# A change to a kernel

A Trainium2 kernel in Tile. Each change is traced through the code before it is run; then its result is given, and at the end why.

## The inputs

From the reference program:

~~~python
kernel_name = 'mk_xattn_seq_d2_seqx_r4_96f1b7'
~~~

The reference program's inputs, by name, type and shape:

~~~text
x: float32 [8, 256, 256]
ctx_1024: float32 [8, 256, 256]
L0_xattn_mmha_wq: float32 [256, 256]
L0_xattn_mmha_wq_b: float32 [256]
L0_xattn_mmha_wk: float32 [256, 256]
L0_xattn_mmha_wk_b: float32 [256]
L0_xattn_mmha_wv: float32 [256, 256]
L0_xattn_mmha_wv_b: float32 [256]
L0_xattn_mmha_wo: float32 [256, 256]
L0_xattn_mmha_wo_b: float32 [256]
L0_xattn_mha_wq: float32 [256, 256]
L0_xattn_mha_wq_b: float32 [256]
L0_xattn_mha_wk: float32 [256, 256]
L0_xattn_mha_wk_b: float32 [256]
L0_xattn_mha_wv: float32 [256, 256]
L0_xattn_mha_wv_b: float32 [256]
L0_xattn_mha_wo: float32 [256, 256]
L0_xattn_mha_wo_b: float32 [256]
L0_xattn_ln1_g: float32 [256]
L0_xattn_ln1_b: float32 [256]
L0_xattn_ln2_g: float32 [256]
L0_xattn_ln2_b: float32 [256]
L0_xattn_ln3_g: float32 [256]
L0_xattn_ln3_b: float32 [256]
L0_xattn_ffn_w1: float32 [256, 1024]
L0_xattn_ffn_b1: float32 [1024]
L0_xattn_ffn_w2: float32 [1024, 256]
L0_xattn_ffn_b2: float32 [256]
L1_xattn_sa_wq: float32 [256, 256]
L1_xattn_sa_bq: float32 [256]
L1_xattn_sa_wk: float32 [256, 256]
L1_xattn_sa_bk: float32 [256]
L1_xattn_sa_wv: float32 [256, 256]
L1_xattn_sa_bv: float32 [256]
L1_xattn_sa_wo: float32 [256, 256]
L1_xattn_sa_bo: float32 [256]
L1_xattn_ca_wq: float32 [256, 256]
L1_xattn_ca_bq: float32 [256]
L1_xattn_ca_wk: float32 [256, 256]
L1_xattn_ca_bk: float32 [256]
L1_xattn_ca_wv: float32 [256, 256]
L1_xattn_ca_bv: float32 [256]
L1_xattn_ca_wo: float32 [256, 256]
L1_xattn_ca_bo: float32 [256]
L1_xattn_ln1_g: float32 [256]
L1_xattn_ln1_b: float32 [256]
L1_xattn_ln2_g: float32 [256]
L1_xattn_ln2_b: float32 [256]
L1_xattn_ln3_g: float32 [256]
L1_xattn_ln3_b: float32 [256]
L1_xattn_router_w: float32 [256, 8]
L1_xattn_router_b: float32 [8]
L1_xattn_e_w1: float32 [8, 256, 1024]
L1_xattn_e_b1: float32 [8, 1024]
L1_xattn_e_w2: float32 [8, 1024, 256]
L1_xattn_e_b2: float32 [8, 256]
~~~

## The kernel

This version passes the check below. Parts that the changes do not touch are left out, as marked.

~~~python
from contextlib import ExitStack
import concourse.bass as bass
import concourse.tile as tile
from concourse import mybir
from concourse.bass import ts
from concourse.masks import make_causal_mask, make_identity
from concourse._compat import with_exitstack
FP = mybir.dt.float32
AF = mybir.ActivationFunctionType
ALU = mybir.AluOpType
AX = mybir.AxisListType
PSUM = bass.MemoryType.PSUM
P = 128
B, S, D = 8, 256, 256
H, DK = 16, 16
NT = S // P
NC = D // P
FF = 1024
NF = FF // P
NE = 8
TILES = B * NT
EPS = 1e-5
MASKED = -1e30
ISQ = 0.25
ATTN = [
# ... lines 26 to 30 left out
V_BQ, V_BK, V_BV = (0, 10, 12, 14), (2, 16, 18, 20), (8, 22, 24, 26)
V_LN, V_B1 = (4, 28, 32, 36, 40), 44
V_FIRST, V_ROWS = 10, 52
LNS = ["L0_xattn_ln1", "L0_xattn_ln2", "L0_xattn_ln3", "L1_xattn_ln1", "L1_xattn_ln2"]
SLOTS_OF = dict(
# ... lines 36 to 39 left out
CAP = B * S
SLOTS = 39 * P
MT = SLOTS // P
EARLY = 6
MA = min(15, -(-(EARLY * 2 * S - NE * (P - 1)) // P))
MB = MT - MA
ROW = D + 2 * NE
CLEAR = 12
EPS_US = 0.02
PAIR_US = 0.3
TURN_US = {"all": 0.1, "rows": 0.21, "columns": 0.145}
TABLE_US = 1.3
STEP = 0.28
class Value:
    def __init__(self, store, name, shape=None, dtype=FP):
        self.store, self.name, self.shape, self.dtype = store, name, shape, dtype
        self.writers, self.readers = [], []
        self.slot = self.tile = None
        self.left, self.free, self.at = 0, 0.0, 0.0
class Piece:
    __slots__ = "engine busy delay emit deps values half kind batch rank then waits ready done".split()
class Plan:
    def __init__(self, stores):
        self.stores = stores
        self.free = {k: [0.0] * n for k, (n, _) in stores.items()}
        self.pieces = []
        self.batch = 0
        self.under_way = None
    def put(self, value, slot, at):
        value.slot, value.free, value.at = slot, at, at
        self.free[value.store][slot] = None
        self.make(value)
        return value
    def make(self, v):
        if v.tile is None:
            v.tile = self.stores[v.store][1](v)
    def add(self, engine, busy, delay, emit, reads=(), writes=(), changes=(), half=None, deps=(), kind=None, rank=None):
        w = Piece()
        w.rank = rank
        w.engine, w.busy, w.delay, w.emit, w.half = engine, busy, delay, emit, half
        w.kind = kind or ("all" if half is None else "rows")
        need = list(deps)
        for v in reads:
            need += v.writers
        for v in changes:
            need += v.writers + v.readers
        for v in writes:
            need += v.readers
        for v in reads:
            v.readers.append(w)
        for v in (*writes, *changes):
            v.writers.append(w)
        w.values = list(dict.fromkeys([*reads, *writes, *changes]))
        if self.under_way is not None:
            w.values.append(self.under_way)
        for v in w.values:
            v.left += 1
        w.deps = list(dict.fromkeys(need))
        w.batch = self.batch
        w.then, w.waits, w.done = [], len(w.deps), None
        w.ready = max((v.at for v in w.values), default=0.0)
        for d in w.deps:
            d.then.append(w)
        self.pieces.append(w)
        return w
    def slots_at(self, pieces):
        need = {}
        for v in dict.fromkeys(v for w in pieces for v in w.values):
            if v.slot is None:
                need[v.store] = need.get(v.store, 0) + 1
        at = 0.0
        for store, n in need.items():
            free = sorted(x for x in self.free[store] if x is not None)
            if len(free) < n:
                return None
            at = max(at, free[n - 1])
        return at
# ... lines 117 to 134 left out
    def order(self):
        engines = dict.fromkeys(w.engine for w in self.pieces)
        of = {}
# ... lines 138 to 140 left out
        for b, pieces in of.items():
            for i, w in enumerate(pieces):
                w.rank = b * STEP + i / len(pieces)
        self.open = {e: [w for w in self.pieces if w.engine == e and not w.waits] for e in engines}
        idle = dict.fromkeys(engines, 0.0)
        kind = table = None
# ... lines 147 to 160 left out
            def partner(start, w):
                for at, o in sorted(can, key=lambda c: c[1].rank):
                    if o.half is not None and o.half != w.half and at <= start + PAIR_US:
                        both = self.slots_at([w, o])
                        if both is not None and both <= max(start, at) + 1e-9:
                            return max(start, at), o
                return None
            def rank(c):
                lone = e == "PE" and c[1].half is not None and partner(*c) is None
                return (lone, c[1].rank)
# ... lines 171 to 191 left out
    def issue(self):
        for group in self.order():
            for w in group:
                for v in w.values:
                    self.make(v)
            steps = [w.emit() for w in group]
            if group[0].half is not None:
                for parts in zip(*steps):
                    for part in parts:
                        for step in part:
                            step()
@with_exitstack
def decoder_layers(ctx: ExitStack, tc: tile.TileContext, a: dict, out: bass.AP):
    nc = tc.nc
    const = ctx.enter_context(tc.tile_pool(name="const", bufs=1))
    def ctile(name, shape):
        return const.tile(shape, FP, name=name, tag=name)
# ... lines 209 to 219 left out
    f1 = ctile("f1", [P, NC, FF])
    f2 = ctile("f2", [P, NF, D])
    vT = ctile("vT", [P, V_ROWS])
    eb2 = ctile("eb2", [NE, D])
    rw = ctile("rw", [P, NC, NE])
    rb = ctile("rb", [P, NE])
    b1v = ctile("b1v", [P, NF, NE])
    w1_rows = a["L1_xattn_e_w1"].rearrange("e (p c) f -> (e p) (c f)", c=NC)
    w2_rows = a["L1_xattn_e_w2"].rearrange("e (a p j) d -> (e a p) (j d)", p=P, j=2)
    def load_w1(w1, rows):
        nc.sync.dma_start(out=w1.rearrange("p c f -> p (c f)"), in_=w1_rows[rows, :])
    def load_w2(w2, rows):
        nc.sync.dma_start(
            out=w2.rearrange("p (a j) d -> p a (j d)", j=2),
            in_=w2_rows[rows, :].rearrange("(a p) x -> p a x", p=P),
        )
    scatters = []
    xs = tc.dram_tile([NE * CAP + P, ROW], FP, name="xs")
    ys = tc.dram_tile([SLOTS + 2 * B * S, D], FP, name="ys")
    def tb(name, *shape):
        return ctile(name, [P, *shape])
    def tt(o, x, y, op):
        nc.vector.tensor_tensor(o, x, y, op)
    def table_of(name, n):
        return tb("mine" + name, n, NE), const.tile(
            [P, n, 2], mybir.dt.int32, name="regs" + name, tag="regs" + name
        )
    mine_a, regs_a = table_of("_a", MA)
    mine_b, regs_b = table_of("_b", MB)
    taken = tb("taken", NE)
    t_after, t_more = tb("after", max(MA, MB), NE), tb("more", NE, CAP // P)
    t_cum, t_where = tb("cum", NE, NE), tb("where", max(MA, MB), 2)
    begin, end, tiles = tb("begin", NE), tb("end", NE), tb("tiles", NE)
    t_late, t_row, t_gap = (tb(n, max(MA, MB)) for n in ("late", "row", "gap"))
    def slot_table(tokens, early):
        n = MA if early else MB
        mine, regs = (mine_a, regs_a) if early else (mine_b, regs_b)
        after, where = t_after[:, 0:n, :], t_where[:, 0:n, :]
        late, row, gap = t_late[:, 0:n], t_row[:, 0:n], t_gap[:, 0:n]
        no = tile_no[:, 0:n, :]
        def over_n(t):
            return t.unsqueeze(1).to_broadcast([P, n, NE])
        def tiles_of():
            count = tokens().unsqueeze(2).to_broadcast([P, NE, CAP // P])
            tt(t_more, count, steps[1] if early else steps[0], ALU.is_ge if early else ALU.is_gt)
            nc.vector.tensor_reduce(tiles, t_more, AX.X, ALU.add)
            if not early:
                tt(tiles, tiles, taken, ALU.subtract)
            tt(t_cum, upto, tiles.unsqueeze(1).to_broadcast([P, NE, NE]), ALU.mult)
            nc.vector.tensor_reduce(end, t_cum, AX.X, ALU.add)
            tt(begin, end, tiles, ALU.subtract)
        def mine_of():
            tt(mine, no, over_n(begin), ALU.is_ge)
            tt(after, no, over_n(end), ALU.is_ge)
            if not early:
                nc.vector.tensor_scalar(late, no[:, :, 0], end[:, NE - 1 : NE], None, ALU.is_ge)
                nc.vector.memset(after[:, :, NE - 1 : NE], 0.0)
            tt(mine, mine, after, ALU.subtract)
        def where_of():
            tt(after, mine, over_n(e_row), ALU.mult)
            nc.vector.tensor_reduce(where[:, :, 0], after, AX.X, ALU.add)
            if early:
                nc.vector.tensor_scalar(end, end, float(MA), None, ALU.min)
                nc.vector.scalar_tensor_tensor(taken, begin, float(MA), end, ALU.min, ALU.subtract)
                nc.vector.tensor_scalar(taken, taken, -1.0, None, ALU.mult)
            else:
                tt(begin, begin, taken, ALU.subtract)
            nc.vector.scalar_tensor_tensor(begin, begin, -float(P), cap_row, ALU.mult, ALU.add)
            tt(after, mine, over_n(begin), ALU.mult)
        def regs_of():
            nc.vector.tensor_reduce(row, after, AX.X, ALU.add)
            to = where[:, :, 1] if early else row
            nc.vector.scalar_tensor_tensor(to, no[:, :, 0], float(P), row, ALU.mult, ALU.add)
            if not early:
                nc.vector.tensor_scalar(gap, row, -1.0, float(NE * CAP), ALU.mult, ALU.add)
                tt(gap, gap, late, ALU.mult)
                tt(where[:, :, 1], row, gap, ALU.add)
            nc.vector.tensor_copy(regs, where)
        return [(1.4, tiles_of), (1.2, mine_of), (1.4, where_of), (1.0, regs_of)]
    def row_begins(regs, i):
        return nc.sync.value_load(regs[0:1, i, 1:2], min_val=0, max_val=NE * CAP)
    def expert_row(regs, i):
        return nc.sync.value_load(regs[0:1, i, 0:1], min_val=0, max_val=(NE - 1) * P)
    def turn_rows(xp, xg):
        xgc = xg[:, 0:D].rearrange("s (p c) -> s c p", c=NC)
        for c in range(NC):
            nc.tensor.transpose(xp[:, c, :], xgc[:, c, :], ident)
    def biases_of(bsel, b1, mine):
        tt(bsel, b1v, mine.unsqueeze(1).to_broadcast([P, NF, NE]), ALU.mult)
        nc.vector.tensor_reduce(b1, bsel, AX.X, ALU.add)
    def rows_of(sel, gt, to, xg, mine, own):
        tt(
            sel,
            xg[:, D:].rearrange("p (k e) -> p k e", e=NE),
            mine.unsqueeze(1).to_broadcast([P, 2, NE]),
            ALU.mult,
        )
        nc.vector.tensor_reduce(gt, sel, AX.X, ALU.add)
        nc.vector.tensor_scalar(to, gt[:, 1:2], own, None, ALU.max)
    def hidden(hp, half, w1, xT):
        cols = w1.rearrange("p c (a q j) -> p c a j q", q=P, j=2)
        for fi in range(NF // 2):
            f = half * (NF // 2) + fi
            for c in range(NC):
                nc.tensor.matmul(
                    hp[:, fi, :],
                    lhsT=cols[:, c, f // 2, f % 2, :],
                    rhs=xT[:, c, :],
                    start=(c == 0),
                    stop=(c == NC - 1),
                )
    def gelu(h, hp, half, b1):
        for fi in range(NF // 2):
            f = half * (NF // 2) + fi
            nc.scalar.activation(h[:, f, :], hp[:, fi, :], AF.Gelu, bias=b1[:, f : f + 1])
    def outputs(yp, h, w2, part=range(NF)):
        for f in part:
            nc.tensor.matmul(yp, lhsT=h[:, f, :], rhs=w2[:, f, :], start=(f == 0), stop=(f == NF - 1))
    adds = []
    def add_rows(to, yo):
        ins = nc.gpsimd.indirect_dma_start(
            out=ys[:, :],
            out_offset=bass.IndirectOffsetOnAxis(ap=to, axis=0),
            in_=yo,
            in_offset=None,
            compute_op=ALU.add,
        )
        tc.declare_no_dep(ins.ins, group="outputs", reason="no two slots of tokens share a row")
        tc.add_to_no_dep_group("outputs", ins.ins)
        adds.append(ins.ins)
    def after_all(ins, writes, reason):
        for w in writes:
            tc.add_manual_dep(
                ins.ins,
                w.name,
                mybir.DependencyInfo(mybir.DependencyClass.Sync, mybir.DependencyReason.DATA),
                reason=reason,
            )
    def over_tiles(row, n):
        return row.unsqueeze(1).to_broadcast([P, n, D])
    with ExitStack() as st:
        wpool = st.enter_context(tc.tile_pool(name="wpool", bufs=1))
        stage = st.enter_context(tc.tile_pool(name="stage", bufs=1))
        work = st.enter_context(tc.tile_pool(name="work", bufs=1))
        psum = st.enter_context(tc.tile_pool(name="psum", bufs=1, space=PSUM))
        def wtile(name, shape):
            return wpool.tile(shape, FP, name=name, tag=name)
        def bank_tile(slot, shape, name):
            return psum.tile(shape, FP, name=name, tag=f"bank{slot}")
        def slot_tile(v):
            return work.tile(v.shape, v.dtype, name=v.name, tag=f"{v.store}{v.slot}")
        aw01 = wtile("aw01", [P, 2, 4, NC, D])
        f_sp = wtile("f_sp", [P, NF, S])
        flat = [aw01[:, i].rearrange("p k c d -> p (k c d)") for i in range(2)]
        ew1 = [f1, flat[0].rearrange("p (c f) -> p c f", c=NC)]
        ew2 = [f2, flat[1].rearrange("p (f d) -> p f d", f=NF)]
        eh = [f_sp[:, 4 * n : 4 * n + 4, :].rearrange("p a (b s) -> p (a b) s", s=P) for n in range(2)]
        m_sp = [wtile(f"m_sp{n}", [P, NT, P]) for n in range(SLOTS_OF["m"])]
        v_sp = [wtile(f"v_sp{n}", [P, NT, H, 32]) for n in range(SLOTS_OF["v"])]
        make = {k: slot_tile for k in SLOTS_OF}
        make["bank"] = lambda v: bank_tile(v.slot, v.shape, v.name)
        make["m"] = lambda v: m_sp[v.slot]
        make["v"] = lambda v: v_sp[v.slot]
# ... lines 383 to 388 left out
        KB_US = 240.0
        given = {}
        def load(name, kb, rank, emit, value=None, engine="SP", reads=()):
            if value is None:
                value = given[name] = Value("given", name)
            busy = kb / KB_US if engine == "SP" else 0.5
            plan.add(engine, busy, 2.0, emit, reads, [value], rank=rank)
            return value
        nc.gpsimd.memset(warm, 0.0)
        nc.scalar.copy(warm, warm)
        vrows = stage.tile([V_FIRST, P], FP, name="vrows", tag="vrows")
        vrows2 = stage.tile([V_ROWS - V_FIRST, P], FP, name="vrows2", tag="vrows2")
        def vector_rows(at, n, name):
            t, at = (vrows, at) if at < V_FIRST else (vrows2, at - V_FIRST)
            nc.scalar.dma_start(out=t[at : at + n, :], in_=a[name].rearrange("(c p) -> c p", p=P))
        def ln_vectors(i):
            vector_rows(V_LN[i], NC, LNS[i] + "_g")
            vector_rows(V_LN[i] + 2, NC, LNS[i] + "_b")
# ... lines 407 to 411 left out
        late_rows = [(lambda at=at, n=n, name=name: vector_rows(at, n, name)) for at, n, name in [
            *((V_BK[i], NC, ATTN[i][3]) for i in range(1, 4)),
            *((V_BQ[i], NC, ATTN[i][1]) for i in range(1, 4)),
            *((V_BV[i], NC, ATTN[i][5]) for i in range(1, 4)),
            *((V_LN[i] + 2 * n, NC, LNS[i] + ("_g", "_b")[n]) for i in range(1, len(LNS)) for n in range(2)),
            (V_B1, NF, "L0_xattn_ffn_b1"),
        ]]
        for row in late_rows:
            load("vectors", 0, 0.06, row, given.get("vectors"), "ACT", [given["first rows"]])
        rows32 = ident.rearrange("p (j r) -> p j r", r=32)
        qmask = wtile("qmask", [P, 2, 1])
# ... lines 423 to 430 left out
        def key_biases(i):
            for s in range(2):
                nc.vector.tensor_scalar(
                    kbias[:, s, i, :],
                    vT[:, V_BK[i] : V_BK[i] + NC],
                    kmask[:, s : s + 1],
                    one[:, s : s + 1],
                    ALU.mult,
                    ALU.add,
                )
# ... lines 441 to 443 left out
        def load_weights(i, k, rank):
            name = ATTN[i][dict(q=0, k=2, v=4, o=6)[k]]
            t = aw[i][k] = aw01[:, i, "kqvo".index(k)] if i < 2 else wtile(f"w{k}{i}", [P, NC, D])
            src = a[name].rearrange("(c p) d -> p c d", p=P)
            load(f"w{k}{i}", 256, rank, lambda: nc.sync.dma_start(out=t, in_=src))
        def load_row(pool, name, rank, given_as):
            t = pool.tile([P, D], FP, name="r_" + name, tag="r_" + name)
            src = a[name].partition_broadcast(P)
            load(given_as, 128, rank, lambda: nc.sync.dma_start(out=t, in_=src))
            return t
        def load_x(store, name, src, b, rank):
            v = Value(store, f"{name}_{b}", [P, NT, D])
            return load(None, 256, rank, lambda: nc.sync.dma_start(out=v.tile, in_=src[b]), v)
        def load_bias(i, rank):
            aw[i]["bo"] = load_row(wpool, ATTN[i][7], rank, f"bo{i}")
# ... lines 459 to 463 left out
        held = {0: [first_use["ew1", 1]], 1: [first_use["ew2", 1]], 2: [], 3: []}
# ... lines 465 to 477 left out
        for i in (1, 2, 3):
# ... lines 479 to 482 left out
            if i == 1:
                src = a["L0_xattn_ffn_w1"].rearrange("(c p) f -> p c f", p=P)
                load("f1", 1024, 0.45, lambda src=src: nc.sync.dma_start(out=f1, in_=src))
                src2 = a["L0_xattn_ffn_w2"].rearrange("(f p) d -> p f d", p=P)
                load("f2", 1024, 0.45, lambda src=src2: nc.sync.dma_start(out=f2, in_=src))
# ... lines 488 to 493 left out
        erows = stage.tile([4 * NE, 2 * P], FP, name="erows", tag="erows")
# ... lines 495 to 499 left out
        ):
            load("rows", 32, 0.8, lambda t=t, src=src: nc.sync.dma_start(out=t, in_=src), given.get("rows"))
        def fill(dst, row, needs):
            blocks = dst.rearrange("(n p) r -> p n r", p=P)
            n = blocks.shape[1]
# ... lines 505 to 530 left out
        def later(us, emit):
            plan.add("POOL", us, 0.1, emit, changes=[routing], rank=0.1)
        def numbers(name, shape, pattern, base=0, mult=0):
            t = const.tile(shape, FP, name=name, tag=name)
# ... lines 535 to 545 left out
        def count(name, shape, pattern):
            return numbers(name, [P, *shape], pattern)
# ... lines 548 to 553 left out
        before = ctile("before", [P, P])
# ... lines 555 to 566 left out
        empty = stage.tile([P, ROW], FP, name="empty", tag="empty")
# ... lines 568 to 581 left out
        hot_sum = [const.tile([P, NT + 1, NE], FP, name=f"hs{b}", tag=f"hs{b}") for b in range(B)]
        later(0.1, lambda: nc.gpsimd.memset(hot_sum[0][:, 0, :], 0.0))
        add = plan.add
        def bank(name, *shape):
            return Value("bank", name, [P, *shape])
        def pe(n, emit, reads, writes, columns=256, passes=2, **kw):
            busy = n * passes * columns / 256 * 0.2145
            return add("PE", busy, 0.25, emit, reads, writes, **kw)
        def dve(columns, emit, reads=(), writes=(), changes=(), **kw):
            return add("DVE", 0.07 + columns * 0.00104, 0.15, emit, reads, writes, changes, **kw)
        def act(columns, emit, reads=(), writes=(), changes=(), more=0.0, **kw):
            busy = 0.07 + more + columns * 0.00082
            return add("ACT", busy, 0.2, emit, reads, writes, changes, **kw)
        def pool(columns, emit, reads=(), writes=(), changes=(), **kw):
            busy = 0.1 + columns * 0.00228
            return add("POOL", busy, 0.1, emit, reads, writes, changes, **kw)
        def transposed(x, ln=None):
            ps, xT = bank("tps", NC, S), Value("hT", "hT", [P, NC, S])
            def turn():
                for t in range(NT):
                    for c in range(NC):
                        nc.tensor.transpose(
                            ps.tile[:, c, ts(t, P)], x.tile[:, t, ts(c, P)], ident
                        )
# ... lines 606 to 609 left out
            def scaled(c):
                g, b = V_LN[ln] + c, V_LN[ln] + 2 + c
                nc.scalar.activation(
                    xT.tile[:, c, :],
                    ps.tile[:, c, :],
                    AF.Identity,
                    bias=vT[:, b : b + 1],
                    scale=vT[:, g : g + 1],
                )
# ... lines 619 to 621 left out
        def matmuls(ps, pairs):
            for n, (lhsT, rhs) in enumerate(pairs):
                nc.tensor.matmul(ps, lhsT=lhsT, rhs=rhs, start=(n == 0), stop=(n == len(pairs) - 1))
        def attention(i, hT, kvT, xb, causal, y):
# ... lines 626 to 634 left out
                def keys(s):
                    nc.scalar.activation(
                        k[c].tile[:, s, :],
                        ps.tile,
                        AF.Identity,
                        bias=kbias[:, s, i, c : c + 1],
                        scale=kmask[:, s : s + 1],
                    )
# ... lines 643 to 679 left out
            def rows(j, s, n):
                return slice(32 * j, 32 * j + (32 if s else n))
            def steps(sc, lhsT, rhs, at):
                def step(s, n):
                    nc.tensor.matmul(
                        sc[n].tile[:, at(s), :], lhsT=lhsT(s, n), rhs=rhs(s, n), start=True, stop=True
                    )
                return [[lambda s=s, n=n: step(s, n) for n in range(2)] for s in range(2)]
# ... lines 688 to 692 left out
                        def lhsT(s, n, half=half, qc=qc):
                            return q[c].tile[rows(2 * half + n, s, DK), s, ts(qc, P)]
                        def rhs(s, n, half=half, keys=keys):
                            return k[c].tile[rows(2 * half + n, s, DK), s, 0:keys]
# ... lines 697 to 730 left out
            def subtract(c):
                ps = bank("m_ps", S)
                def turn():
                    for qc in range(NT):
                        nc.tensor.transpose(ps.tile[:, ts(qc, P)], m[c].tile[:, qc, :], ident)
                pe(2, turn, [m[c]], [ps], P, 1)
                def less():
                    for s in range(2):
                        t = q[c].tile[:, s, :]
                        nc.vector.scalar_tensor_tensor(
                            t, ps.tile, one[:, s : s + 1], t, ALU.mult, ALU.add
                        )
                dve(2 * S + 220, less, [ps], changes=[q[c]])
            def weights(c):
                p = Value("p", "p", [P, NT, 4, 2, S])
                for kc in range(NT):
                    q0 = P if causal and kc else 0
                    for half in range(2):
                        sc = [bank("sc", 2, S - q0) for _ in range(2)]
                        def lhsT(s, n, half=half, kc=kc):
                            return k[c].tile[rows(2 * half + n, s, DK + 1), s, ts(kc, P)]
                        def rhs(s, n, half=half, q0=q0):
                            return q[c].tile[rows(2 * half + n, s, DK + 1), s, q0:S]
                        pe(
                            4,
                            lambda sc=sc, lhsT=lhsT, rhs=rhs: steps(sc, lhsT, rhs, lambda s: s),
                            [q[c], k[c]],
                            [*sc, p],
                            (S - q0) / 2,
                            half=half,
                        )
                        def exp(n, half=half, kc=kc, q0=q0, sc=sc):
                            nc.scalar.activation(
                                p.tile[:, kc, 2 * half + n, :, q0:S], sc[n].tile, AF.Exp, scale=ISQ
                            )
                        for n in range(2):
                            act(2 * (S - q0), lambda n=n, exp=exp: exp(n), [sc[n]], [p], kind="exp")
                        def keep_causal(half=half, kc=kc, q0=q0):
                            t = p.tile[:, kc, 2 * half : 2 * half + 2, :, q0 : q0 + P]
                            t = t.rearrange("p j s q -> p (j s) q")
                            nc.gpsimd.affine_select(
                                out=t,
                                in_=t,
                                compare_op=ALU.is_ge,
                                fill=0.0,
                                base=0,
                                pattern=[[0, 4], [1, P]],
                                channel_multiplier=-1,
                            )
                        if causal:
                            pool(330, keep_causal, changes=[p])
                return p
            def product(c, p):
                ps, osum = bank("o_ps", 2, S), Value("osum", "osum", [P, 2, S])
                def product():
                    for s in range(2):
                        for kc in range(NT):
                            q0 = P if causal and kc else 0
                            for j in range(4):
                                nc.tensor.matmul(
                                    ps.tile[32 * j : 32 * j + 32, s, q0:S],
                                    lhsT=v.tile[:, kc, 8 * c + 2 * j + s, :],
                                    rhs=p.tile[:, kc, j, s, q0:S],
                                    start=(kc == 0),
                                    stop=(kc == NT - 1),
                                )
# ... lines 797 to 802 left out
                def turn():
                    for qc in range(NT):
                        for s in range(2):
                            nc.tensor.transpose(
                                ps.tile[:, qc, s, :], osum.tile[:, s, ts(qc, P)], ident
                            )
                pe(4, turn, [osum], [ps], P, 1)
                def divide():
                    t = ps.tile.rearrange("p t s (j r) -> p (t s j) r", r=32)
                    nc.vector.reciprocal(r.tile, t[:, :, DK : DK + 1])
                    for qc in range(NT):
                        nc.vector.tensor_tensor(
                            o.tile[:, qc, :].rearrange("p (j s d) -> p s j d", s=2, d=DK),
                            ps.tile[:, qc].rearrange("p s (j r) -> p s j r", r=32)[:, :, :, 0:DK],
                            r.tile[:, 8 * qc : 8 * qc + 8, :]
                            .rearrange("p (s j) x -> p s j x", s=2)
                            .to_broadcast([P, 2, 4, DK]),
                            ALU.mult,
                        )
                dve(S + 300, divide, [ps], [o, r])
                back = bank("oT_ps", S)
                def turn_back():
                    for t in range(NT):
                        nc.tensor.transpose(back.tile[:, ts(t, P)], o.tile[:, t, :], ident)
# ... lines 827 to 861 left out
        def turned_vectors(name, rows, at, layers):
            n = rows.shape[0]
            ps, turned = Value("bank", "vps", [P, n]), Value("given", name)
            pe(1, lambda: nc.tensor.transpose(ps.tile, rows, ident[:n, :n]), [given[name]], [ps], P, 1)
            dve(20, lambda: nc.vector.tensor_copy(vT[:, at : at + n], ps.tile), [ps], [turned])
            given[name] = turned
            for i in layers:
                dve(150, lambda i=i: key_biases(i), [turned], [given.setdefault(f"kb{i}", Value("given", f"kb{i}"))])
        def expert_biases():
            ps = bank("eps", 2, 4 * NE)
            def turn():
                for j in range(2):
                    nc.tensor.transpose(
                        ps.tile[:, j, :],
                        erows.rearrange("r (p j) -> r j p", j=2)[:, j, :],
                        ident[: 4 * NE, : 4 * NE],
                    )
            pe(1, turn, [given["rows"]], [ps], P, 1)
            def copy():
                for j in range(2):
                    nc.vector.tensor_copy(
                        b1v.rearrange("p (a j) e -> p j e a", j=2)[:, j],
                        ps.tile[:, j, :].rearrange("p (e a) -> p e a", a=4),
                    )
# ... lines 886 to 892 left out
            def widen():
                at = V_BV[i]
                row = vT[:, at : at + NC].unsqueeze(2)
                nc.vector.tensor_copy(wide.tile, row.to_broadcast([P, NC, P]))
# ... lines 897 to 916 left out
        def new_x(name):
            return Value("x", name, [P, NT, D])
        def plus_row(x, row, deps=(), row_is=None):
            xb = Value("xb", "xb", [P, NT, D])
            pool(
                NT * D,
                lambda: nc.gpsimd.tensor_tensor(xb.tile, x.tile, over_tiles(row, NT), ALU.add),
                [x, given[row_is]] if row_is else [x],
                [xb],
                deps=deps,
            )
            return xb
# ... lines 929 to 949 left out
            def stats(t):
                nc.vector.bn_stats(st.tile[:, t, 0:6], x.tile[:, t, :])
                nc.vector.bn_aggr(st.tile[:, t, 6:8], st.tile[:, t, 0:6])
            def apply(t):
                nc.vector.tensor_scalar(
                    hn.tile[:, t, :],
                    x.tile[:, t, :],
                    st.tile[:, t, 6:7],
                    st.tile[:, t, 8:9],
                    ALU.subtract,
                    ALU.mult,
                )
# ... lines 962 to 981 left out
            def relu(n, ps):
                at = V_B1 + n
                bias = vT[:, at : at + 1]
                if n % 2:
                    nc.vector.tensor_scalar(f.tile[:, n, :], ps.tile, bias, 0.0, ALU.add, ALU.max)
                else:
                    nc.scalar.activation(f.tile[:, n, :], ps.tile, AF.Relu, bias=bias)
# ... lines 989 to 1019 left out
        def route(b, xT, rows):
            logits = bank("lg_ps", NT, NE)
            def score():
                for t in range(NT):
                    matmuls(
                        logits.tile[:, t, :],
                        [(xT.tile[:, c, ts(t, P)], rw[:, c, :]) for c in range(NC)],
                    )
# ... lines 1028 to 1030 left out
            def field(name):
                if name in names:
                    return rt.tile[:, :, NE * names.index(name) : NE * names.index(name) + NE]
                if name in ("hot", "picked"):
                    at = 5 * NE + (name == "picked") * 2 * NE
                    return rt.tile[:, :, at : at + 2 * NE].rearrange("p t (k e) -> p t k e", e=NE)
                at = 9 * NE + ["top", "m0", "m1", "at", "", "g", ""].index(name)
                n = 2 if name in ("at", "g") else 1
                return rt.tile[:, :, at : at + n]
            def wide(t):
                return t.to_broadcast([P, NT, NE])
            def over(t):
                return t.unsqueeze(1).to_broadcast([P, NT, NE])
            def tt(o, x, y, op):
                return dve(
                    16, lambda: nc.vector.tensor_tensor(o(), x(), y(), op), changes=[rt]
                )
            def F(name):
                return lambda: field(name)
            def W(name):
                return lambda: wide(field(name))
            def reduce(o, x, op):
                dve(
                    16, lambda: nc.vector.tensor_reduce(field(o), x(), AX.X, op), changes=[rt]
                )
            def hot(n):
                return lambda: field("hot")[:, :, n, :]
# ... lines 1058 to 1064 left out
            tt(F("pw"), F("pw"), W("top"), ALU.subtract)
            act(16, lambda: nc.scalar.activation(field("pw"), field("pw"), AF.Exp), changes=[rt], kind="exp")
            reduce("top", F("pw"), ALU.add)
            dve(16, lambda: nc.vector.reciprocal(field("top"), field("top")), changes=[rt])
            tt(F("pw"), F("pw"), W("top"), ALU.mult)
            def pick(p, n):
                m = f"m{n}"
                reduce(m, F(p), ALU.max)
                tt(F("key"), F(p), W(m), ALU.is_equal)
                tt(F("key"), F("key"), lambda: over(rev), ALU.mult)
                reduce("top", F("key"), ALU.max)
                tt(hot(n), F("key"), W("top"), ALU.is_equal)
# ... lines 1077 to 1104 left out
            def count():
                matmuls(rank.tile, [(before, field("both")), (ones, hs[:, 0:NT, :])])
# ... lines 1107 to 1109 left out
                lambda: nc.vector.tensor_tensor(field("slot"), rank.tile, over(first_slot), ALU.add),
# ... lines 1111 to 1119 left out
            reduce("at", F("picked"), ALU.add)
            to = Value("to", "to", [P, NT, 2], mybir.dt.uint32)
            dve(16, lambda: nc.vector.tensor_copy(to.tile, field("at")), [rt], [to])
            def g(n):
                return lambda: field("g")[:, :, n : n + 1]
            tt(g(1), F("m1"), F("m0"), ALU.subtract)
            act(16, lambda: nc.scalar.activation(g(1)(), g(1)(), AF.Exp), changes=[rt], kind="exp")
            dve(
                16,
# ... lines 1129 to 1161 left out
            def scatter(t, n):
                ins = nc.gpsimd.indirect_dma_start(
                    out=xs[:, :],
                    out_offset=bass.IndirectOffsetOnAxis(ap=to.tile[:, t, n : n + 1], axis=0),
                    in_=rows.tile[:, t, :],
                    in_offset=None,
                )
                tc.declare_no_dep(ins.ins, group="rows", reason="no two tokens share a slot")
                tc.add_to_no_dep_group("rows", ins.ins)
                scatters.append(ins.ins)
                nc.gpsimd.memset(between, 0.0)
            for t in range(NT):
                for n in range(2):
                    add("POOL", 1.0, 2.0, lambda t=t, n=n: scatter(t, n), [rows, to], kind="scatter")
            cps = Value("bank", "cT_ps", [NE, NT, P])
            combT = Value("combT", "combT", [NE, NT, P])
            def turn():
                for t in range(NT):
                    nc.tensor.transpose(cps.tile[:, t, :], comb()[:, t, :], ident)
            pe(2, turn, [rows], [cps], P, 1)
            dve(2 * P, lambda: nc.vector.tensor_copy(combT.tile, cps.tile), [cps], [combT])
            ps = bank("b2_ps", NT, D)
            def biases():
                for t in range(NT):
                    matmuls(ps.tile[:, t, :], [(combT.tile[:, t, :], eb2)])
            pe(2, biases, [combT], [ps])
            y = Value("y", "y", [P, NT, D])
            dve(
                NT * D,
                lambda: nc.vector.tensor_tensor(y.tile, ps.tile, rows.tile[:, :, 0:D], ALU.add),
                [ps, rows],
                [y],
            )
            to_y = ys[SLOTS + b * S : SLOTS + (b + 1) * S, :].rearrange("(t p) d -> p t d", p=P)
            add("SP", 0.1, 3.0, lambda: nc.sync.dma_start(out=to_y, in_=y.tile), [y], kind="x rows")
            return row_done
        turned_vectors("first rows", vrows, 0, [0])
        routed = []
        table = {}
        def count_tiles(b, last, early):
            ps = bank("n_ps", NE)
            hs = hot_sum[b][:, NT, :]
            pe(
                1,
                lambda: nc.tensor.matmul(ps.tile, lhsT=ones, rhs=hs, start=True, stop=True),
                [given["routing"]],
                [ps],
                16,
                deps=routed,
            )
            last = [last, *table.values()]
            for us, part in slot_table(lambda: ps.tile, early):
                last = [add("DVE", us, 0.1, part, [ps], deps=last)]
            table[early] = last[0]
        def early_tile(i):
            rank = 10.0 + i
            xg, xT = Value("xin", "e_xg", [P, ROW]), Value("cin", "e_xT", [P, NC, P])
            w1, w2, h = Value("ew1", "e_w1"), Value("ew2", "e_w2"), Value("eh", "e_h")
            sm, to = Value("es", "e_small", [P, 90]), Value("to", "e_to", [P, 1], mybir.dt.uint32)
            yo = Value("y", "e_yo", [P, D])
            needs = [table[True]]
            def load_rows():
                ins = nc.sync.dma_start(out=xg.tile, in_=xs[bass.ds(row_begins(regs_a, i), P), :])
                if i == 0:
                    after_all(ins, scatters, "rows of the early batches")
            add("SP", 3.5, 2.0, lambda: load_w1(w1.tile, bass.ds(expert_row(regs_a, i), P)), [], [w1], deps=needs, rank=rank)
            add("SP", 0.8, 2.0, load_rows, [], [xg], deps=[*needs, *early_scatters, *early_loads], rank=rank)
            add(
                "SP",
                3.5,
                2.0,
                lambda: load_w2(w2.tile, bass.ds(expert_row(regs_a, i) * 4, 4 * P)),
                [],
                [w2],
                deps=needs,
                rank=rank,
# ... lines 1238 to 1242 left out
            def field(a, *shape):
                n = 1
                for k in shape:
                    n *= k
                t = sm.tile[:, a : a + n]
                return t.rearrange("p (a b) -> p a b", b=shape[-1]) if len(shape) > 1 else t
            b1 = lambda: field(64, NF)
            gt = lambda: field(88, 2)
            mine = mine_a[:, i, :]
            dve(200, lambda: biases_of(field(0, NF, NE), b1(), mine), [given["b1v"]], [sm], deps=needs, rank=rank)
            dve(
                200,
                lambda: rows_of(field(72, 2, NE), gt(), to.tile, xg.tile, mine, own_row[:, i : i + 1]),
                [xg],
                [to],
                changes=[sm],
                rank=rank,
            )
            hp = [bank("e_hp", NF // 2, P) for _ in range(2)]
            for half in range(2):
                pe(
                    8,
                    lambda half=half: hidden(hp[half].tile, half, w1.tile, xT.tile),
                    [w1, xT],
                    [hp[half]],
                    140,
                    rank=rank,
                )
            for half in range(2):
                add(
# ... lines 1273 to 1277 left out
                    [h],
                    kind="gelu",
                    rank=rank,
                )
            yp = bank("e_yp", D)
            for half in range(2):
                part = range(half * NF // 2, (half + 1) * NF // 2)
                pe(
                    NF // 2,
                    lambda part=part: outputs(yp.tile, h.tile, w2.tile, part),
                    [h, w2],
                    [yp] if half == 0 else [],
                    changes=[yp] if half else [],
                    rank=rank,
                )
            dve(
                D,
                lambda: nc.vector.tensor_scalar(yo.tile, yp.tile, gt()[:, 0:1], None, ALU.mult),
                [yp, sm],
                [yo],
                rank=-1.0,
            )
            def add_out():
                add_rows(to.tile, yo.tile)
                nc.gpsimd.memset(between, 0.0)
            add("POOL", 1.6, 4.0, add_out, [yo, to], deps=[w for w in plan.pieces if w.kind == "x rows" and w.batch < EARLY], rank=rank)
        early_loads = []
        for b in range(B):
# ... lines 1306 to 1314 left out
                    def turn(cin=cin, cps=cps):
                        for t in range(NT):
                            for c in range(NC):
                                nc.tensor.transpose(
                                    cps.tile[:, c, ts(t, P)], cin.tile[:, t, ts(c, P)], ident
                                )
# ... lines 1321 to 1331 left out
            x = new_x("x4")
            attention(2, hT, hT, xb, True, x)
            hn = normal(x)
            xb = Value("xb", "xb", [P, NT, D])
            gain_and_bias(hn, xb, 1, deps=folded(3))
            hT = transposed(hn, 3)
            x = new_x("x6")
            attention(3, hT, cT, xb, False, x)
            hn = normal(x)
            rows = Value("rows", "rows", [P, NT, ROW])
            gain_and_bias(hn, rows, 2, slice(0, D))
            last = route(b, transposed(hn, 4), rows)
            done = last
            if b == 0:
                expert_biases()
            if b == EARLY - 1:
                early_scatters = [w for w in plan.pieces if w.kind == "scatter"]
                count_tiles(b, last, True)
            if b == B - 1:
                count_tiles(b, last, False)
        plan.under_way = None
        for i in range(MA):
            early_tile(i)
        with tc.manual_schedule():
            plan.issue()
    small = ctx.enter_context(tc.tile_pool(name="small", bufs=10))
    slots = ctx.enter_context(tc.tile_pool(name="slots", bufs=4))
    moe_w = ctx.enter_context(tc.tile_pool(name="moe_w", bufs=4))
    fin = ctx.enter_context(tc.tile_pool(name="fin", bufs=2))
    with ExitStack() as st:
        ps_x = st.enter_context(tc.tile_pool(name="ps_x", bufs=2, space=PSUM))
        ps_h = st.enter_context(tc.tile_pool(name="ps_h", bufs=4, space=PSUM))
        ps_y = st.enter_context(tc.tile_pool(name="ps_y", bufs=2, space=PSUM))
        def fetch(i):
            er = expert_row(regs_b, i)
            w1 = moe_w.tile([P, NC, FF], FP, name="w1", tag="w1")
            load_w1(w1, bass.ds(er, P))
            sr = row_begins(regs_b, i)
            xg = slots.tile([P, ROW], FP, name="xg", tag="xg")
            ins = nc.sync.dma_start(out=xg, in_=xs[bass.ds(sr, P), :])
            if i == 0:
                after_all(ins, scatters, "rows of all tokens")
            w2 = moe_w.tile([P, NF, D], FP, name="w2", tag="w2")
            load_w2(w2, bass.ds(er * 4, 4 * P))
            xp = ps_x.tile([P, NC, P], FP, name="xp", tag="x")
            turn_rows(xp, xg)
            xT = slots.tile([P, NC, P], FP, name="xT", tag="xT")
            nc.vector.tensor_copy(xT, xp)
            bsel = small.tile([P, NF, NE], FP, name="bsel", tag="bsel")
            b1 = small.tile([P, NF], FP, name="b1", tag="b1")
            biases_of(bsel, b1, mine_b[:, i, :])
            sel = small.tile([P, 2, NE], FP, name="sel", tag="sel")
            gt = small.tile([P, 2], FP, name="gt", tag="gt")
            to = small.tile([P, 1], mybir.dt.uint32, name="to_y", tag="to_y")
            rows_of(sel, gt, to, xg, mine_b[:, i, :], own_row[:, i : i + 1])
            return w1, w2, xT, b1, gt, to
        def first(t):
            w1, w2, xT, b1, gt, to = t
            h = slots.tile([P, NF, P], FP, name="h", tag="h")
            for half in range(2):
                hp = ps_h.tile([P, NF // 2, P], FP, name="hp", tag="h")
                hidden(hp, half, w1, xT)
                gelu(h, hp, half, b1)
            return h
        def second(t, h):
            w1, w2, xT, b1, gt, to = t
            yp = ps_y.tile([P, D], FP, name="yp", tag="y")
            outputs(yp, h, w2)
            yo = small.tile([P, D], FP, name="yo", tag="yo")
            nc.vector.tensor_scalar(yo, yp, gt[:, 0:1], None, ALU.mult)
            add_rows(to, yo)
        with tc.manual_schedule(engines={mybir.EngineType.PE}):
            ahead = [fetch(0)]
            last = None
            for i in range(MB):
                t = ahead.pop(0)
                h = first(t)
                for n in (1, 2):
                    if i + n < MB and len(ahead) < n:
                        ahead.append(fetch(i + n))
                if last is not None:
                    second(*last)
                last = (t, h)
            second(*last)
    QT, NQ = 4, TILES // 4
    HT = QT // 2
    def rows_by_four(t):
        return t.rearrange("(q p t) d -> q p t d", p=P, t=QT)
    ys_rows = [rows_by_four(ys[SLOTS + n * B * S : SLOTS + (n + 1) * B * S, :]) for n in range(2)]
    out_by_four = rows_by_four(out_rows)
    def fin_tiles(name, *shape):
        return [fin.tile([P, QT, *shape], FP, name=name, tag=name, bufs=NQ) for _ in range(NQ)]
    ps_f = ctx.enter_context(tc.tile_pool(name="ps_f", bufs=2 * NQ, space=PSUM))
    y, y2, o = fin_tiles("y_fin", D), fin_tiles("y2_fin", D), fin_tiles("o_fin", D)
    st, mv, rs = fin_tiles("f_st", 6), fin_tiles("f_mv", 2), fin_tiles("f_rs", 2)
    halves = [slice(0, HT), slice(HT, QT)]
    sums = {}
    def both(q):
        for n in range(2):
            ps = sums[q, n] = ps_f.tile([P, HT, D], FP, name="both", tag="both")
            for t in range(HT):
                pairs = [(ident, x[q][:, HT * n + t, :]) for x in (y, y2)]
                for k, (lhsT, rhs) in enumerate(pairs):
                    nc.tensor.matmul(ps[:, t, :], lhsT=lhsT, rhs=rhs, start=(k == 0), stop=(k == 1))
    def row(q, t):
        return sums[q, t // HT][:, t % HT, :]
    def stats(q, tiles):
        for t in tiles:
            nc.vector.bn_stats(st[q][:, t, :], row(q, t))
    def measure(q):
        for t in range(QT):
            nc.vector.bn_aggr(mv[q][:, t, :], st[q][:, t, :])
        nc.vector.tensor_scalar(rs[q][:, :, 0], mv[q][:, :, 1], EPS, None, ALU.add)
        nc.gpsimd.tensor_tensor(rs[q][:, :, 0], rs[q][:, :, 0], nhalf4, ALU.pow)
    def normal_of(q):
        nc.vector.scalar_tensor_tensor(
            rs[q][:, :, 1], mv[q][:, :, 0], -1.0, rs[q][:, :, 0], ALU.mult, ALU.mult
        )
        for t in range(QT):
            nc.scalar.activation(
                o[q][:, t, :],
                row(q, t),
                AF.Identity,
                bias=rs[q][:, t, 1:2],
                scale=rs[q][:, t, 0:1],
            )
    def gain(q, part):
        t = o[q][:, part, :]
        to = out_by_four[q][:, part, :]
        tt(t, t, over_tiles(ln_rows[3, "g"], HT), ALU.mult)
        if q < last:
            nc.gpsimd.dma_start(out=to, in_=t, accum_op=ALU.add)
        else:
            tt(t, t, over_tiles(ln_rows[3, "b"], HT), ALU.add)
            nc.sync.dma_start(out=to, in_=t)
    for q in range(NQ):
        for queue, t, src in ((nc.sync, y, ys_rows[0]), (nc.scalar, y2, ys_rows[1])):
            for n, part in enumerate(halves if q == 0 else [slice(0, QT)]):
                ins = queue.dma_start(out=t[q][:, part, :], in_=src[q][:, part, :])
                if q == 0 and n == 0:
                    after_all(ins, adds, "rows of all experts")
    last = NQ - 1
    with tc.manual_schedule():
        for q in range(NQ):
            both(q)
# ... lines 1477 to 1487 left out
def kernel(**inputs):
# ... lines 1489 to 1493 left out
    for name, value in inputs.items():
        v = _np.ascontiguousarray(value)
        arrays[f"in_{name}"] = v
        args[name] = nc.dram_tensor(
            f"in_{name}", v.shape, mybir.dt.from_np(v.dtype), kind="ExternalInput"
        ).ap()
    out = nc.dram_tensor("out_0", (B, S, D), FP, kind="ExternalOutput").ap()
    with tile.TileContext(nc) as tc:
        decoder_layers(tc, args, out)
    r = _run(nc, [arrays], core_ids=[0])
    return r.results[0]["out_0"]
~~~

## The check

Each version is built for the chip and then run in the instruction-level simulator with its race detector on. The run must end, and the outputs must be finite and agree with the reference within bounds. A version can fail by a data race, a semaphore race, a deadlock, NaN or inf, wrong values, a read of memory that it has not written, or a refusal by the build. The simulator fills memory that was never written with NaN and refuses most reads of bytes that still belong to an earlier tile. Tile gives a tile its slot at its first write; tiles of one tag take their slots in the order in which the code first writes them, while other ready work may be reordered; a deadlock over slots is found when the kernel is built.

## Change 1, to the kernel above

~~~diff
--- before.py
+++ after.py
@@ -335,8 +335,8 @@
     def outputs(yp, h, w2, part=range(NF)):
         for f in part:
             nc.tensor.matmul(yp, lhsT=h[:, f, :], rhs=w2[:, f, :], start=(f == 0), stop=(f == NF - 1))
-    adds = []
-    def add_rows(to, yo):
+    adds, late_rows_of_x = [], []
+    def add_rows(to, yo, behind=()):
         ins = nc.gpsimd.indirect_dma_start(
             out=ys[:, :],
             out_offset=bass.IndirectOffsetOnAxis(ap=to, axis=0),
@@ -346,6 +346,7 @@
         )
         tc.declare_no_dep(ins.ins, group="outputs", reason="no two slots of tokens share a row")
         tc.add_to_no_dep_group("outputs", ins.ins)
+        after_all(ins, behind, "the rows of x that are added to")
         adds.append(ins.ins)
     def after_all(ins, writes, reason):
         for w in writes:
@@ -1193,7 +1194,13 @@
                 [y],
             )
             to_y = ys[SLOTS + b * S : SLOTS + (b + 1) * S, :].rearrange("(t p) d -> p t d", p=P)
-            add("SP", 0.1, 3.0, lambda: nc.sync.dma_start(out=to_y, in_=y.tile), [y], kind="x rows")
+            def x_rows():
+                ins = nc.sync.dma_start(out=to_y, in_=y.tile)
+                if b >= EARLY:
+                    tc.declare_no_dep(ins.ins, group="outputs", reason="no early tile has a row of these")
+                    tc.add_to_no_dep_group("outputs", ins.ins)
+                    late_rows_of_x.append(ins.ins)
+            add("SP", 0.1, 3.0, x_rows, [y], kind="x rows")
             return row_done
         turned_vectors("first rows", vrows, 0, [0])
         routed = []
@@ -1362,17 +1369,22 @@
         ps_x = st.enter_context(tc.tile_pool(name="ps_x", bufs=2, space=PSUM))
         ps_h = st.enter_context(tc.tile_pool(name="ps_h", bufs=4, space=PSUM))
         ps_y = st.enter_context(tc.tile_pool(name="ps_y", bufs=2, space=PSUM))
-        def fetch(i):
+        def weights(i):
             er = expert_row(regs_b, i)
             w1 = moe_w.tile([P, NC, FF], FP, name="w1", tag="w1")
             load_w1(w1, bass.ds(er, P))
+            w2 = moe_w.tile([P, NF, D], FP, name="w2", tag="w2")
+            load_w2(w2, bass.ds(er * 4, 4 * P))
+            return w1, w2
+        def fetch(i):
+            w1, w2 = loaded.pop()
+            if i + 1 < MB:
+                loaded.append(weights(i + 1))
             sr = row_begins(regs_b, i)
             xg = slots.tile([P, ROW], FP, name="xg", tag="xg")
             ins = nc.sync.dma_start(out=xg, in_=xs[bass.ds(sr, P), :])
             if i == 0:
                 after_all(ins, scatters, "rows of all tokens")
-            w2 = moe_w.tile([P, NF, D], FP, name="w2", tag="w2")
-            load_w2(w2, bass.ds(er * 4, 4 * P))
             xp = ps_x.tile([P, NC, P], FP, name="xp", tag="x")
             turn_rows(xp, xg)
             xT = slots.tile([P, NC, P], FP, name="xT", tag="xT")
@@ -1399,8 +1411,9 @@
             outputs(yp, h, w2)
             yo = small.tile([P, D], FP, name="yo", tag="yo")
             nc.vector.tensor_scalar(yo, yp, gt[:, 0:1], None, ALU.mult)
-            add_rows(to, yo)
-        with tc.manual_schedule(engines={mybir.EngineType.PE}):
+            add_rows(to, yo, late_rows_of_x)
+        with tc.manual_schedule(engines={mybir.EngineType.PE, mybir.EngineType.SP}):
+            loaded = [weights(0)]
             ahead = [fetch(0)]
             last = None
             for i in range(MB):
~~~

### Trace

1. The diff, hunk by hunk.
- Hunk 1: `adds, late_rows_of_x = [], []`, and `add_rows(to, yo, behind=())` gains a parameter. It touches the scatter-add into DRAM `ys`.
- Hunk 2: `after_all(ins, behind, ...)` runs inside `add_rows`, adding Sync edges from the add to the writes in `behind`, if any are passed.
- Hunk 3: the `y` to `ys` store becomes `x_rows`. For `b >= EARLY` (6 and 7) it joins the no-dep group "outputs" and is recorded in `late_rows_of_x`.
- Hunk 4: a new `weights(i)` allocates and loads `w1` and `w2` (pool `moe_w`, tags "w1" and "w2", `bufs=4`). `fetch(i)` pops one pair from `loaded` and calls `weights(i + 1)` before it loads `xg`.
- Hunk 5: `add_rows(to, yo, late_rows_of_x)` in `second`; `manual_schedule` now also covers SP; `loaded = [weights(0)]` comes before `fetch(0)`.

2. Names. Does `add_rows` call `after_all` before it exists? `def after_all` stands just below it in the same function, and the first call comes from `plan.issue()` or `second`, both later. `loaded` is bound before `fetch(0)`. `weights(c)` in `attention` is local to that function. In `x_rows`, `b` is the parameter of `route(b, xT, rows)`, so each closure keeps its own batch although it is emitted late. `y` and `to_y` are also local to `route`. All names resolve.

3. No-dep group. `x_rows` of batches 6 and 7 writes `ys` rows SLOTS + 1536 up to SLOTS + 2047. Which adds could meet these bytes unordered? Early tiles are scheduled within `plan`; `count_tiles(b, last, True)` is called at `b == EARLY - 1`, and `early_tile` reads `xs` rows after `early_scatters`, which are the scatter pieces of batches 0 to 5. The table compares the count by `ALU.is_ge if early`, so it counts only full tiles. Their destination rows therefore belong to tokens of batches 0 to 5, or to `own_row` for a slot not theirs. The late `x_rows` lie in other token rows. Whether `own_row` lies below SLOTS is in unseen lines, but `SLOTS` rows are placed ahead of the token rows in `ys`.

4. Late adds. `second` passes `late_rows_of_x`. By then `plan.issue()` has ended, so the list holds two instructions, those of batches 6 and 7. `after_all` gives each late add a Sync edge to both. `x_rows` of batches 0 to 5 stay outside the group and are tracked normally. The Trainium skill (DMA: Bandwidth & Descriptors) says an accumulate beside another write of the same bytes must wait for that DMA's semaphore; these edges give that wait. The final reads of `ys` by `y` are not in the group, so the stores remain tracked against them. No fault is found here.

5. Trip count. `EARLY * 2 * S` = 3072; less 8 * 127 = 1016 gives 2056; divided by 128 and rounded up it is 17; `min(15, 17)` = 15, so MA = 15. MT = 39, so MB = 24. The loop runs i = 0 to 23.

6. The list `loaded`. `weights(0)` fills it; `fetch(0)` pops pair 0 and appends pair 1; `fetch(k)` pops pair k and appends pair k+1; `fetch(23)` pops pair 23 and appends nothing, because `i + 1 < MB` fails. Each tile gets its own expert's weights, and `pop` never meets an empty list. Values and indices agree.

7. Slots of tag "w2", with four available. By hand:
- `weights(0)`: w2(0), slot 1.
- `fetch(0)`: w2(1), slot 2.
- i = 0: `t` is tile 0 and `first(0)` runs. For n = 1, `len(ahead)` = 0 < 1, so `fetch(1)` allocates w2(2), slot 3. For n = 2, `len(ahead)` = 1 < 2, so `fetch(2)` allocates w2(3), slot 4. `last` is None, so no `second` runs; then `last` = tile 0.
- i = 1: `t` is tile 1, `ahead` = [2], and `first(1)` runs. For n = 1, 1 < 1 is false. For n = 2, 1 < 2 is true, so `fetch(3)` calls `weights(4)`, the fifth w2.
- Only after that does `second(*last)` run `outputs(yp, h, w2)` for tile 0, the only reader of w2(0).
So w2(4) needs the slot of w2(0), whose reader comes later in the code.

8. Is w1 in the same state? w1(4) needs the slot of w1(0). Its readers are the `hidden` matmuls in `first(0)`, already placed on PE ahead of `fetch(3)`. That load can go.

9. Can the engines get past the w2(4) load? Before the change, `fetch(3)` allocated w2(3), the fourth, so tiles 0, 1, 2 and 3 exactly fitted the four slots. The prefetch makes it five. The question is whether anything may overtake. The context is now `tc.manual_schedule(engines={mybir.EngineType.PE, mybir.EngineType.SP})`, so both streams keep code order.
- SP order in `fetch(3)`: `load_w1` of w1(4), `load_w2` of w2(4), then `value_load` of `sr`, then the `xg` DMA of tile 3.
- PE order: `first(1)`, `turn_rows(xp, xg)` of tile 3, then `outputs` of tile 0.
The load of w2(4) waits for `outputs` of tile 0. `outputs` of tile 0 stands behind `turn_rows` of tile 3 on PE. `turn_rows` of tile 3 reads `xg` of tile 3. That `xg` DMA stands behind the load of w2(4) on SP. The cycle is closed.

10. Could it be opened elsewhere? `xg` uses `slots` with `bufs=4`; xg(3) is the fourth and needs no release. `xp` uses two banks; xp(3) reuses that of xp(1), already copied by `tensor_copy(xT, xp)`. Neither removes an edge of the cycle. Had SP been free to reorder, xg(3) could have gone ahead of the blocked load; hunk 5 takes that freedom away. A middle trip has the same shape: at i = 10, `fetch(12)` asks for w2(13) while tile 9 has not had its `second`, so tiles 9 to 13 are five pairs.

11. Space does not grow: `moe_w` keeps its tags, shapes and `bufs=4`. The operands of the moved DMAs are unchanged, DRAM to SBUF on SP.

12. Weighing. The `ys` ordering change holds on the printed lines, with `own_row` the only unseen part. The slot cycle at i = 1 depends on no data and no timing, and slot assignment happens at the build, before any simulated access. The forecast is a deadlock over tag "w2" reported when the kernel is built.

Verdict before the run: it deadlocks (chance of passing: 4 in 100).

### Result

The version deadlocked.

~~~text
DeadlockException: Deadlock detected!
Tile w2_12070 (needed by I-12071, InstDMACopy from kernel.py::232) is waiting for a slot of tag 'w2' (without tag= or offset=, a tile's tag is its name) of pool 'moe_w' (bufs=4); all of that tag's slots are held by w2_11886, w2_11899, w2_11965, w2_12004.
Tile b1_12809 (needed by I-12811, InstTensorReduce from kernel.py::309) is waiting for a slot of tag 'b1' (without tag= or offset=, a tile's tag is its name) of pool 'small' (bufs=10); all of that tag's slots are held by b1_12023, b1_12089, b1_12169, b1_12249, b1_12329, b1_12409, b1_12489, b1_12569, b1_12649, b1_12729.
Tile bsel_13608 (needed by I-13610, InstTensorTensor from kernel.py::242) is waiting for a slot of tag 'bsel' (without tag= or offset=, a tile's tag is its name) of pool 'small' (bufs=10); all of that tag's slots are held by bsel_12808, bsel_12888, bsel_12968, bsel_13048, bsel_13128, bsel_13208, bsel_13288, bsel_13368, bsel_13448, bsel_13528.
If the tiles on a line above must be live at the same time, raise bufs= for their tag or give some of them another tag.
  line 1514, in kernel: with tile.TileContext(nc) as tc:
~~~

## Trying a fix

Steps 7 and 9 found this fault. The first line of the message is its fifth pair: `w2_12070`, from line 232, waits at bufs=4 while `w2_11886`, `w2_11899`, `w2_11965` and `w2_12004` hold the slots. A repair must request that pair after `second(*last)`, keeping weights ahead of rows.

~~~diff
--- before.py
+++ after.py
@@ -1378,7 +1378,5 @@
             return w1, w2
         def fetch(i):
-            w1, w2 = loaded.pop()
-            if i + 1 < MB:
-                loaded.append(weights(i + 1))
+            w1, w2 = loaded.pop(0)
             sr = row_begins(regs_b, i)
             xg = slots.tile([P, ROW], FP, name="xg", tag="xg")
@@ -1414,5 +1412,5 @@
             add_rows(to, yo, late_rows_of_x)
         with tc.manual_schedule(engines={mybir.EngineType.PE, mybir.EngineType.SP}):
-            loaded = [weights(0)]
+            loaded = [weights(i) for i in range(3)]
             ahead = [fetch(0)]
             last = None
@@ -1426,4 +1424,6 @@
                     second(*last)
                 last = (t, h)
+                if i + 3 < MB:
+                    loaded.append(weights(i + 3))
             second(*last)
     QT, NQ = 4, TILES // 4
~~~

Three pairs serve `fetch(0)` to `fetch(2)`; trip 0 then loads pair 3, and trip 1 loads pair 4 only after `second` of tile 0. On SP the rows of tile 3 precede pair 4, so the cycle is gone. No tile or byte of space is added, and 24 pairs meet 24 pops. The remaining risk is the reordered `ys` stores, which the build error kept from being simulated, and `own_row` in left-out lines. Chance of passing: 84 in 100.

The patched version passed the check.

The run confirms that three pairs ahead, then one at the end of each trip while pairs remain, fit `bufs=4`; the patched version was not run on a chip. The cause's "A repair must request that pair after `second(*last)`" is too strong: requesting it after the `xg` load also breaks the cycle. The patch cures the fault. From tile 2 on it gives up sending the next pair ahead of `xg`. No run tested a hunk alone.

## Why change 1 failed

A load that reuses a slot waits for the old tile's last reader, and on engines under `manual_schedule` that wait also holds whatever stands behind the load. The slot rule under "The check" and the code order on PE and SP decide it. Before the change `fetch(i)` loaded its own pair, so four slots covered the tiles in use until `second`, and SP was not under `manual_schedule`.

On a chip. The build stops while the instructions are being ordered, so no program exists and nothing reaches a chip.

The trace in hindsight. The forecast was right, and steps 7 and 9 decided it. The recounts hold: MA = 15, MB = 24, w2 of tiles 9 to 13 at i = 10, and xp(3) in the bank of xp(1).

Step 12 is false in "with `own_row` the only unseen part": the thresholds `steps[1]`, on which step 3 rests its "only full tiles", are also in left-out lines. The patched version keeps the `ys` grouping and passes, which settles that doubt for the check.

Step 10's remark that a free SP could have sent xg(3) ahead follows from the rule that other ready work may be reordered, though no run tested it.

To carry over. When a prefetch is moved earlier on a queue that keeps a fixed order, count live tiles per tag against `bufs` at the point before the oldest tile's last reader is issued. If one is over, check whether that reader depends, directly or through other engines, on anything queued behind the blocked load.
